# A change to a kernel

A Trainium2 kernel in raw Bass. Each change is traced through the code before it is run; then its result is given, and at the end why.

## The inputs

From the reference program:

~~~python
kernel_name = 'mk_flamingo_gated_d2_seqx_r8_8a50b4'
~~~

The reference program's inputs, by name, type and shape:

~~~text
x: float32 [8, 128, 128]
ctx_1024: float32 [8, 128, 128]
mask_Bx1xSxS2_ik1: int32 [8, 1, 128, 128]
mask_BxS2_if1: int32 [8, 128]
g_xattn: float32 [2]
g_ffn: float32 [2]
L0_xattn_w_out: float32 [128, 128]
L0_xattn_b_out: float32 [128]
L0_ffn_gate_w1: float32 [128, 128]
L0_ffn_gate_b1: float32 [128]
L0_ffn_gate_w2: float32 [8, 128]
L0_ffn_gate_b2: float32 [8]
L0_ffn_W1: float32 [512, 128]
L0_ffn_b1: float32 [512]
L0_ffn_W2: float32 [128, 512]
L0_ffn_b2: float32 [128]
L0_ffn_TW1: float32 [8, 512, 128]
L0_ffn_Tb1: float32 [8, 512]
L0_ffn_TW2: float32 [8, 128, 512]
L0_ffn_Tb2: float32 [8, 128]
L1_xattn_Wq_w: float32 [128, 128]
L1_xattn_Wq_b: float32 [128]
L1_xattn_Wk_w: float32 [128, 128]
L1_xattn_Wk_b: float32 [128]
L1_xattn_Wv_w: float32 [128, 128]
L1_xattn_Wv_b: float32 [128]
L1_ffn_w_router: float32 [16, 128]
L1_ffn_gate_up_proj: float32 [16, 128, 512]
L1_ffn_down_proj: float32 [16, 256, 128]
L1_ffn_w_gate: float32 [256, 128]
L1_ffn_w_up: float32 [256, 128]
L1_ffn_w_down: float32 [128, 256]
~~~

## The kernel

This version passes the check below. Parts that the changes do not touch are left out, as marked.

~~~python
from contextlib import ExitStack
import concourse.bass as bass
from concourse import mybir
ALU = mybir.AluOpType
ACT = mybir.ActivationFunctionType
F32 = mybir.dt.float32
BF16 = mybir.dt.bfloat16
I32 = mybir.dt.int32
U32 = mybir.dt.uint32
X = mybir.AxisListType.X
P = 128
MASKED_L0 = -1.0e22
MASKED_L1 = -1.0e30
EPS = 1e-5
LN_EXP_SET = "natural_log_exp_and_others"
EXP_SET = "exp_and_others"
NO_TOKEN = 1 << 20
def flamingo_gated_blocks(nc, a, out):
    B, S, D = a["x"].shape
    HEADS = 16
    HD = D // HEADS
    E0, F0, _ = a["L0_ffn_TW1"].shape
    FC = F0 // P
    RO = P // E0
    E1, _, F1X2 = a["L1_ffn_gate_up_proj"].shape
    F1 = F1X2 // 2
    C1 = F1 // P
    assert S == P and D == P and B == 8 and HD * HEADS == D
    SCALE = float(D) ** -0.5
    HG = 4
    HB = HD + 1
    VAL_STEP = P + HB
    UB = HEADS // HG
    UNITS = UB * B
    TILES = B * S // P + E1 - 1
    MAX_INNER = (TILES - 2) // 4
    MIN_INNER = 2
    LOADED = 4 * MAX_INNER + 5
    ROW = D + 1
    RECORD = ROW + D
    ctx = ExitStack()
    with ctx:
        def sb(name, shape, dt=F32):
            return ctx.enter_context(nc.sbuf_tensor(name, shape, dt))
        def ps(name, n=1):
            return ctx.enter_context(nc.psum_tensor(name, [P, 512 * n], F32))
        score_banks = [ps(f"bank{i}") for i in range(3)]
        pair_T = ps("pair_T", 2)
        bank = score_banks + [pair_T[:, 0:512], pair_T[:, 512:1024]] + [ps(f"bank{i}") for i in range(5, 8)]
        sorted_rows = nc.dram_tensor("sorted_rows", (LOADED * P, RECORD), F32, kind="Internal").ap()
        x = sb("x", [P, B, D])
# ... lines 52 to 73 left out
        tw1 = sb("tw1", [P, F0 // RO, D])
        tw2 = sb("tw2", [P, D // RO, F0])
        gate_up = sb("gate_up", [P, E1, 2 * F1])
        down = sb("down", [P, E1, C1, D])
        ident = sb("ident", [P, P])
        ident_b = sb("ident_b", [P, P], BF16)
        before = sb("before", [P, P], BF16)
# ... lines 81 to 87 left out
        empty_row = sb("empty_row", [P, RECORD])
# ... lines 89 to 106 left out
        probsT = [keys2[:, HG * (2 + 2 * i):HG * (4 + 2 * i), :] for i in range(2)]
# ... lines 108 to 150 left out
        silu_g = [tail[:, 2 + 2 * i:4 + 2 * i, :].rearrange("p c t -> p (c t)") for i in range(2)]
        act_T = [tail[:, 6 + 2 * i:8 + 2 * i, :] for i in range(2)]
        y_out = [tail[:, 10 + i, :] for i in range(4)]
        w_tile = [tail[:, 14 + 4 * i:18 + 4 * i, :] for i in range(2)]
        sorted_in = early[:, :, :].rearrange("p c t -> p (c t)")[:, 0:LOADED * ROW].rearrange("p (t r) -> p t r", r=ROW)
        LOADS = [(0, 2), (2, 5), (5, LOADED)]
        acc_in = keys2
        ACC_LOADS = [(0, 2), (2, 6), (6, LOADED)]
        OUT_BANKS = (7, 2, 3, 6)
        SHARED = [(0, 0, 0, 1), (1, 0, 2, 3), (0, 1, 4, 5), (1, 1, 0, 1)]
        xs_in = [sb(f"xs_in{i}", [P, D]) for i in range(2)]
        token_of = [sb(f"token_of{i}", [P, 1], I32) for i in range(4)]
        names = """gates_loaded x_loaded0 x_loaded1 x_loaded2 c_loaded0 c_loaded1 c_loaded2 mask_loaded0 mask_loaded1 mask_turned0 mask_turned1 w_loaded small_loaded tw1_loaded tw2_loaded experts_loaded
            vector_step scalar_step pool_step
            ident_made consts_bf16 consts_made eps_made empty_made heads_made spread_made tanh_made
            bq_scaled wout_scaled x_plus_bout vh_scaled pad_copied pad_made mask_made
            var_ready rstd_ready rstd1_ready xn_written rows_T rows_T_out_v rows_T_out_s
            pre_ready pre_out_v pre_out_s keys_made vals_made
            scores max_made probs_made probs_T probs_T_out heads_out heads_T_out heads_back o_normed o_T o_T_out
            projected x1_made xn2_made xn2_T xn2_T_out gate_hidden gate_summed
            gate_out g_made g_spread g_mixed mb1_made g_rows_made mixed mixed_out hidden gelu_made ffn_out x2_made
            var3_ready rstd3_ready xn3_made xn3_T xn3_T_out q_ready q_out scores1 max1_made probs1 rden1_made probs1_T probs1_T_out
            attn1 x3_made var4_ready rstd4_ready xn4_made xn4_T xn4_T_out
            logits logit_max_made exp_made score_made one_hot_made ranks slots_made tiles_made rows_scaled rows_filled rows_sorted
            acc_loaded0 acc_loaded1 acc_loaded2
            shared_hidden shared_silu shared_act shared_out acc_made
            tiles_loaded0 tiles_loaded1 tiles_loaded2 tile_copied w_copied tile_T tile_T_out tile_gate tile_up tile_silu tile_act
            tile_y y_ready last_scattered fours_scattered scatter_begun y_scattered0 y_scattered1 y_scattered2 y_scattered3""".split()
        sem = {n: ctx.enter_context(nc.semaphore(n)) for n in names}
        y_scattered = [sem[f"y_scattered{i}"] for i in range(4)]
        block = ctx.enter_context(nc.Block())
        def as_row(v):
            return v.rearrange("(a d) -> a d", a=1)
        def as_col(v):
            return v.rearrange("(d a) -> d a", a=1)
        def vals_data(i):
            return vals[i][:, :].rearrange("p (g x) -> p g x", x=VAL_STEP)[:, :, 0:P].rearrange("p g (h e) -> p g h e", e=32)
        def vals_window(i, g, h):
            at = (g // 2) * 2 * VAL_STEP + (g % 2) * P + 32 * h
            return vals[i][:, at:at + 32]
        def heads_in(i):
            return bank[i][:, 0:2 * P].rearrange("p (k h e) -> p k h e", k=2, e=32)[:, :, :, 0:2 * HB].rearrange(
                "p k h (j e) -> p k j h e", e=HB)
        def in_bank(i, n=4):
            return bank[i][:, 0:n * P].rearrange("p (b t) -> p b t", t=P)
        PAIRS = UNITS // 2
        END = PAIRS + 5
        GROUPS = [(-1, "cT", 0, 3, "s"), (-1, "cT", 1, 4, "s"), (-1, "xn", 0, 1, "v"),
# ... lines 199 to 203 left out
        PARTS = [(0, 1), (1, 4), (4, 8)]
        W_GROUPS = [(0, 2), (2, 4), (4, 8), (8, 12), (12, 16), (16, 19)]
        def group(what, j):
            return [g[1:3] for g in GROUPS].index((what, j))
        def pre_emptied(what, j):
            n = group(what, j)
            e = GROUPS[n][4]
            return sem["pre_out_" + e], sum(g[4] == e for g in GROUPS[:n + 1])
        def groups_at(s, engine=None):
            return [(n, *g[1:]) for n, g in enumerate(GROUPS) if g[0] == s and engine in (None, g[4])]
        def chain_row(p, offset):
            b, r = divmod(p - offset, 2)
            return b if r == 0 and 0 <= b < B else None
        HEADS_AT, BACK_AT, OUT_AT, GATE_AT = 3, 4, 5, 6
        def score_bank(u):
            return 6 if u == 3 else u % 3 if u < 3 else (u - 1) % 3
        STEPS = END
        @block.sync
        def _(sp):
            def load(dst, src, s, **kw):
                sp.dma_start(dst, src, **kw).then_inc(sem[s], 16)
            def load_x(i):
                rows = slice(*PARTS[i])
                load(x[:, rows, :], a["x"][rows].rearrange("b s d -> s b d"), f"x_loaded{i}")
            def load_mask(h):
                rows = slice(4 * h, 4 * h + 4)
                load(mask_i[:, rows, :], a["mask_Bx1xSxS2_ik1"][rows].rearrange("b o s k -> s (b o) k"),
                     f"mask_loaded{h}")
            load_x(0)
            load_mask(0)
            load_x(1)
            load_x(2)
            load_mask(1)
            for slot, name in ((WO, "L0_xattn_w_out"), (GW1, "L0_ffn_gate_w1"), (WK, "L1_xattn_Wk_w"),
                               (WV, "L1_xattn_Wv_w"), (WQ, "L1_xattn_Wq_w")):
                load(w_raw[:, slot, :], a[name], "w_loaded")
            for slot, name, n in ((W1, "L0_ffn_W1", FC), (WG, "L1_ffn_w_gate", C1), (WU, "L1_ffn_w_up", C1)):
                load(w_raw[:, slot:slot + n, :], a[name].rearrange("(c f) h -> f c h", c=n), "w_loaded")
            load(w_raw[:, W2:W2 + FC, :], a["L0_ffn_W2"].rearrange("h (c f) -> h c f", c=FC), "w_loaded")
            load(w_raw[:, WD:WD + C1, :], a["L1_ffn_w_down"].rearrange("h (c f) -> h c f", c=C1), "w_loaded")
            load(w_small[0:E0, 0, :], a["L0_ffn_gate_w2"], "w_loaded")
            load(w_small[0:E1, 1, :], a["L1_ffn_w_router"], "w_loaded")
            load(b_out[:], as_row(a["L0_xattn_b_out"]).partition_broadcast(P), "small_loaded")
            load(b_v[:], as_row(a["L1_xattn_Wv_b"]).partition_broadcast(P), "small_loaded")
            for dst, name in ((b_g1, "L0_ffn_gate_b1"), (b_q, "L1_xattn_Wq_b"), (b_k, "L1_xattn_Wk_b"),
                              (b_g2, "L0_ffn_gate_b2")):
                load(dst[:], as_col(a[name]), "small_loaded")
            load(b_1[:], a["L0_ffn_b1"].rearrange("(c f) -> f c", c=FC), "small_loaded", allow_slow_non_contiguous=True)
            load(tb1[:], a["L0_ffn_Tb1"], "small_loaded")
            load(tb2[0:E0, :], a["L0_ffn_Tb2"], "small_loaded")
            load(tb2[E0:E0 + 1, :], as_row(a["L0_ffn_b2"]), "small_loaded")
            load(pad_i, a["mask_BxS2_if1"].rearrange("(o b) k -> o b k", o=1).partition_broadcast(P), "small_loaded")
            sp.wait_ge(sem["mask_made"], 2)
            load(mask_next[32:P, 4:8, :], mask_b[0:P - 32, 4:8, :], "mask_turned1")
            load(mask_next[0:32, 4:8, :], mask_b[P - 32:P, 4:8, :], "mask_turned1")
            for e in range(E0):
                load(tw1[RO * e:RO * e + RO, :, :], a["L0_ffn_TW1"][e].rearrange("(q r) h -> r q h", r=RO), "tw1_loaded")
            for e in range(E0):
                load(tw2[RO * e:RO * e + RO, :, :], a["L0_ffn_TW2"][e].rearrange("(q r) f -> r q f", r=RO), "tw2_loaded")
            load(gate_up[:], a["L1_ffn_gate_up_proj"].rearrange("e h f -> h e f"), "experts_loaded")
            load(down[:], a["L1_ffn_down_proj"].rearrange("e (c f) h -> f e c h", c=C1), "experts_loaded")
            sp.wait_ge(sem["empty_made"], 3)
            load(sorted_rows.rearrange("(t p) r -> p t r", p=P),
                 empty_row[:, :].unsqueeze(1).to_broadcast([P, LOADED, RECORD]), "rows_filled")
            sp.wait_ge(sem["rows_sorted"], 16 * B)
            for i in range(len(LOADS)):
                lo, hi = LOADS[i]
                load(sorted_in[:, lo:hi, :], sorted_rows[lo * P:hi * P, 0:ROW].rearrange("(t p) r -> p t r", p=P),
                     f"tiles_loaded{i}")
                lo, hi = ACC_LOADS[i]
                load(acc_in[:, lo:hi, :], sorted_rows[lo * P:hi * P, ROW:RECORD].rearrange("(t p) d -> p t d", p=P),
                     f"acc_loaded{i}")
            sp.wait_ge(sem["tiles_made"], 1)
            inner = sp.value_load(inner_i[0:1, 0:1], min_val=MIN_INNER, max_val=MAX_INNER)
            for slot in y_scattered:
                sp.wait_ge(slot, 16 * inner + 16)
            sp.sem_inc(sem["fours_scattered"], 1)
            sp.wait_ge(sem["last_scattered"], 16)
        @block.gpsimd
        def _(pool):
            steps = [0]
            def step(i):
                steps[0] += 1
                i.then_inc(sem["pool_step"], 1)
                pool.wait_ge(sem["pool_step"], steps[0])
# ... lines 289 to 301 left out
            def make_vals(b):
                if b >= 2:
                    pool.wait_ge(sem["heads_out"], UB * (b - 1))
                pool.tensor_copy(vals_data(b % 2)[:, :, :, 0:HD], c[:, b, :].rearrange("p (g h d) -> p g h d", h=HG, d=HD)
                                 ).then_inc(sem["vals_made"], 1)
            def make_keys(b):
                pool.wait_ge(*pre_emptied("cT", 1 + b // 4))
                if b >= 2:
                    pool.wait_ge(sem["scores"], UB * (b - 1))
                pool.tensor_tensor(keys[b % 2], cT[:, b:b + 1, :].to_broadcast([P, HG, P]),
                                   quad_of[:, :].unsqueeze(2).to_broadcast([P, HG, P]), ALU.mult
                                   ).then_inc(sem["keys_made"], 1)
            def make_rstd(b):
                pool.wait_ge(sem["var_ready"], b + 4)
                step(pool.tensor_tensor(var_ln[:, b:b + 1], mv[:, 1, b, 1:2], eps[:], ALU.add))
                pool.tensor_tensor(rstd[:, 1, b:b + 1], var_ln[:, b:b + 1], minus_half[:], ALU.pow
                                   ).then_inc(sem["rstd1_ready"], 1)
            def first_rstd(i):
                lo, hi = PARTS[i]
                pool.wait_ge(sem["var_ready"], i + 1)
                step(pool.tensor_tensor(var_ln[:, lo:hi], mv[:, 0, lo:hi, 1], eps[:, :].to_broadcast([P, hi - lo]), ALU.add))
                pool.tensor_tensor(rstd[:, 0, lo:hi], var_ln[:, lo:hi], minus_half[:, :].to_broadcast([P, hi - lo]), ALU.pow
                                   ).then_inc(sem["rstd_ready"], 1)
            first_rstd(0)
            pool.wait_ge(sem["c_loaded0"], 16)
            make_vals(0)
            first_rstd(1)
            pool.wait_ge(sem["heads_made"], 1)
            make_keys(1)
            pool.wait_ge(sem["c_loaded1"], 16)
            make_vals(1)
            pool.wait_ge(sem["mask_loaded1"], 16)
            pool.wait_ge(sem["mask_made"], 1)
            pool.tensor_scalar(mask_b[:, 4:8, :], mask_i[:, 4:8, :], 0.0, MASKED_L0, ALU.is_equal, ALU.mult
# ... lines 336 to 338 left out
            pool.wait_ge(sem["tanh_made"], 1)
            pool.wait_ge(sem["small_loaded"], 11 * 16)
            step(pool.tensor_scalar(b_out[:], b_out[:], tgate[:, 0:1], None, ALU.mult))
            pool.tensor_scalar(b_q[:], b_q[:], SCALE, None, ALU.mult).then_inc(sem["bq_scaled"], 1)
# ... lines 343 to 370 left out
            make_rstd(1)
            pool.wait_ge(sem["c_loaded2"], 16)
            make_vals(4)
            pool.memset(empty_row[:, 0:D], 0.0).then_inc(sem["empty_made"], 1)
            pool.memset(empty_row[:, ROW:RECORD], 0.0).then_inc(sem["empty_made"], 1)
            pool.iota(empty_row[:, D:ROW].bitcast(I32), [[0, 1]], base=NO_TOKEN, channel_multiplier=0
                      ).then_inc(sem["empty_made"], 1)
# ... lines 378 to 380 left out
                make_keys(b)
                make_rstd(b - 3)
                make_vals(b)
            for b in range(B - 3, B):
                make_rstd(b)
            pool.wait_ge(*pre_emptied("v", 1))
            pool.tensor_scalar(vh[:], vh[:], tgate[:, 1:2], None, ALU.mult).then_inc(sem["vh_scaled"], 1)
            pool.wait_ge(sem["g_made"], 1)
            pool.wait_ge(sem["consts_made"], 3)
            pool.tensor_copy(g_rows[0:E0, :, :], gT[:, :].unsqueeze(2).to_broadcast([E0, B, P])
                             ).then_inc(sem["g_rows_made"], 1)
            pool.wait_ge(sem["slots_made"], 1)
            pool.wait_ge(sem["rows_filled"], 16)
            for b in range(B):
                pool.wait_ge(sem["rows_scaled"], b + 1)
                pool.wait_ge(sem["acc_made"], b + 1)
                pool.indirect_dma_start(
                    out=sorted_rows, in_=x_rows[:, b, :], in_offset=None,
                    out_offset=bass.IndirectOffsetOnAxis(ap=slot_i[:, b:b + 1].bitcast(U32), axis=0)
                ).then_inc(sem["rows_sorted"], 16)
            pool.wait_ge(sem["tiles_made"], 1)
            inner = pool.value_load(inner_i[0:1, 0:1], min_val=MIN_INNER, max_val=MAX_INNER)
            def scatter_rows(k, t, done=None):
                pool.wait_ge(sem["y_ready"], 2 * t + 2)
                pool.sem_inc(sem["scatter_begun"], 1)
                pool.indirect_dma_start(
                    out=out.rearrange("b s d -> (b s) d"), in_=y_out[k], in_offset=None, bounds_check=B * S - 1,
                    oob_is_err=False,
                    out_offset=bass.IndirectOffsetOnAxis(ap=token_of[k][:, 0:1].bitcast(U32), axis=0)
                ).then_inc(done or y_scattered[k], 16)
# ... lines 411 to 417 left out
        def _(act):
            A = nc.scalar.activation
            steps = [0]
            def step(i):
                steps[0] += 1
                i.then_inc(sem["scalar_step"], 1)
                act.wait_ge(sem["scalar_step"], steps[0])
            def inv_std(n, rows, done):
                step(A(var_ln[:, rows], mv[:, n, rows, 1], ACT.Ln, bias=eps[:, 0:1]))
                A(rstd[:, n, rows], var_ln[:, rows], ACT.Exp, scale=-0.5).then_inc(sem[done], 1)
            for i, (lo, hi) in enumerate(PARTS):
                act.dma_start(c[:, lo:hi, :], a["ctx_1024"][lo:hi].rearrange("b s d -> s b d")).then_inc(sem[f"c_loaded{i}"], 16)
            act.dma_start(gates[:, 0:2], as_row(a["g_xattn"]).partition_broadcast(P)).then_inc(sem["gates_loaded"], 16)
            act.dma_start(gates[:, 2:4], as_row(a["g_ffn"]).partition_broadcast(P)).then_inc(sem["gates_loaded"], 16)
            nc.scalar.preload_act_table_set(EXP_SET)
            def empty_groups(s):
                for n, what, j, at, e in groups_at(s, "s"):
                    act.wait_ge(sem["pre_ready"], n + 1)
                    if what == "k":
                        act.wait_ge(sem["small_loaded"], 11 * 16)
                        i = A(kT[:, 4 * j:4 * j + 4, :], in_bank(at), ACT.Identity, bias=b_k[:, 0:1])
                    elif what == "cT":
# ... lines 440 to 449 left out
            act.wait_ge(sem["mask_made"], 1)
            act.dma_start(mask_next[32:P, 0:4, :], mask_b[0:P - 32, 0:4, :]).then_inc(sem["mask_turned0"], 16)
            act.dma_start(mask_next[0:32, 0:4, :], mask_b[P - 32:P, 0:4, :]).then_inc(sem["mask_turned0"], 16)
            def exps(u):
                act.wait_ge(sem["max_made"], u + 1)
                if u >= 4:
                    act.wait_ge(sem["probs_T"], u - 3)
                for h in range(HG):
                    i = A(probs[u % 4][:, h, :], bank[score_bank(u)][:, h * P:(h + 1) * P], ACT.Exp, bias=neg_max[:, u, h:h + 1])
                i.then_inc(sem["probs_made"], 1)
            for p in range(STEPS):
                b = chain_row(p, OUT_AT)
                if b is not None:
                    act.wait_ge(sem["o_T"], b + 1)
                    A(oT[:], bank[6][:, 2 * P:3 * P], ACT.Copy).then_inc(sem["o_T_out"], 1)
                b = chain_row(p, GATE_AT)
                if b is not None:
                    act.wait_ge(sem["xn2_T"], b + 1)
                    A(xnT[:, b, :], bank[7][:, 0:P], ACT.Copy).then_inc(sem["xn2_T_out"], 1)
                if p < PAIRS:
                    exps(2 * p)
                b = chain_row(p, GATE_AT)
                if b is not None:
                    act.wait_ge(sem["gate_hidden"], b + 1)
                    A(relu_out[:], bank[7][:, P:2 * P], ACT.Relu, bias=b_g1[:, 0:1], accum_out=h_sum[:, b:b + 1]
                      ).then_inc(sem["gate_summed"], 1)
                    act.wait_ge(sem["gate_summed"], b + 1)
                b = chain_row(p, HEADS_AT)
                if b is not None:
                    act.wait_ge(sem["heads_out"], UB * (b + 1))
                    if b >= 1:
                        act.wait_ge(sem["heads_back"], b)
                    A(o_headsT[:], in_bank(5, 2), ACT.Copy).then_inc(sem["heads_T_out"], 1)
                if p < PAIRS:
                    exps(2 * p + 1)
                if p == 0:
                    act.wait_ge(sem["gates_loaded"], 32)
                    A(tgate[:], gates[:], ACT.Tanh).then_inc(sem["tanh_made"], 1)
                empty_groups(p)
            act.wait_ge(sem["gate_out"], 1)
            A(gT[:], bank[2][0:E0, 0:B], ACT.Identity, scale=1.0 / S, bias=b_g2[:, 0:1]).then_inc(sem["g_made"], 1)
            nc.scalar.preload_act_table_set("gelu_apprx_tanh_and_others")
            act.wait_ge(sem["mb1_made"], 1)
            for b in range(B):
                act.wait_ge(sem["hidden"], b + 1)
                for f in range(FC):
# ... lines 496 to 499 left out
            for s in range(B + 6):
# ... lines 501 to 516 left out
                if 3 <= s < B + 3:
                    b = s - 3
                    act.wait_ge(sem["probs1_T"], b + 1)
                    if b >= 2:
                        act.wait_ge(sem["attn1"], b - 1)
                    A(p1T[b % 2][:], bank[6][:, 0:P], ACT.Copy).then_inc(sem["probs1_T_out"], 1)
                if 1 <= s < B + 1:
                    b = s - 1
                    act.wait_ge(sem["xn3_T"], b + 1)
                    A(xnT[:, b, :], bank[2 + b % 2][:, 0:P], ACT.Copy).then_inc(sem["xn3_T_out"], 1)
                if s < B:
                    act.wait_ge(sem["var3_ready"], s + 1)
                    inv_std(2, slice(s, s + 1), "rstd3_ready")
                if 6 <= s:
                    b = s - 6
                    act.wait_ge(sem["xn4_T"], b + 1)
                    A(xnT[:, b, :], bank[7][:, 0:P], ACT.Copy).then_inc(sem["xn4_T_out"], 1)
            act.wait_ge(sem["logit_max_made"], 1)
            A(score[:], logit_max[:], ACT.Exp, scale=-1.0).then_inc(sem["exp_made"], 1)
            def shared_silu(i):
                act.wait_ge(sem["shared_hidden"], 2 * i + 1)
                A(silu_sh[i], bank[SHARED[i][2]][:], ACT.Silu).then_inc(sem["shared_silu"], 1)
            def scale_rows(lo, hi):
                for b in range(lo, hi):
                    A(x_rows[:, b, 0:D], xn[:, b, :], ACT.Copy, scale=score[:, b:b + 1]).then_inc(sem["rows_scaled"], 1)
            shared_silu(0)
            shared_silu(1)
            act.wait_ge(sem["score_made"], 1)
            scale_rows(0, 4)
            shared_silu(2)
            scale_rows(4, B)
            shared_silu(3)
            act.wait_ge(sem["tiles_made"], 1)
            inner = act.value_load(inner_i[0:1, 0:1], min_val=MIN_INNER, max_val=MAX_INNER)
            def tile_T_out(k, t):
                act.wait_ge(sem["tile_T"], t + 1)
                A(xs_T[k % 2], bank[k % 2][:, 0:P], ACT.Copy).then_inc(sem["tile_T_out"], 1)
            def w_copy(k, t, e):
                if t is not None:
                    act.wait_ge(sem["tile_up"], t - 1)
                A(w_tile[k % 2].rearrange("p c f -> p (c f)"),
                  gate_up[:, bass.ds(e, 1), :].rearrange("p a f -> p (a f)"), ACT.Copy).then_inc(sem["w_copied"], 1)
            def tile_silu(k, t):
                act.wait_ge(sem["tile_gate"], t + 1)
                A(silu_g[k % 2], bank[2 + k % 2][:, 0:F1], ACT.Silu).then_inc(sem["tile_silu"], 1)
            def experts_of(t, n):
                _, e = nc.values_load_multi_w_load_instructions(
                    tile_expert[0:1, bass.ds(t, n)], engines=(mybir.EngineType.Activation,), min_val=0, max_val=E1 - 1,
                    skip_runtime_bounds_check_because="a count, and clamped to the last expert where it is computed")
                return e
            def four(i, n=4):
                e = experts_of(4 * i + 3, n)
                for k in range(n):
                    t = 4 * i + k
                    w_copy(k + 3, t + 3, e[k])
                    tile_T_out(k + 3, t + 3)
                    tile_silu(k + 2, t + 2)
            act.wait_ge(sem["experts_loaded"], 32)
            e = experts_of(0, 3)
            w_copy(0, None, e[0])
            w_copy(1, None, e[1])
            tile_T_out(0, 0)
            tile_T_out(1, 1)
            tile_silu(0, 0)
            w_copy(2, 2, e[2])
            tile_T_out(2, 2)
            tile_silu(1, 1)
            four(0)
            with act.Fori(1, inner) as i:
                four(i)
# ... lines 587 to 589 left out
        def _(v):
            steps = [0]
            def step(i):
                steps[0] += 1
                i.then_inc(sem["vector_step"], 1)
                v.wait_ge(sem["vector_step"], steps[0])
            def row_stats(n, b):
                step(v.bn_stats(stats[:, b, :], x[:, b, :]))
                return v.bn_aggr(mv[:, n, b, :], stats[:, b, :])
            def normed(n, b, done):
                v.tensor_scalar(xn[:, b, :], x[:, b, :], mv[:, n, b, 0:1], rstd[:, n, b:b + 1],
                                ALU.subtract, ALU.mult).then_inc(sem[done], 1)
# ... lines 602 to 611 left out
            def first_stats(j):
                v.wait_ge(sem[f"x_loaded{j}"], 16)
                for b in range(*PARTS[j]):
                    i = v.bn_stats(stats[:, b, :], x[:, b, :])
                step(i)
                for b in range(*PARTS[j]):
                    i = v.bn_aggr(mv[:, 0, b, :], stats[:, b, :])
                i.then_inc(sem["var_ready"], 1)
            def make_mask():
                v.wait_ge(sem["mask_loaded0"], 16)
                v.tensor_scalar(mask_b[:, 0:4, :], mask_i[:, 0:4, :], 0.0, MASKED_L0, ALU.is_equal, ALU.mult
                                ).then_inc(sem["mask_made"], 1)
            def first_normed(j):
                v.wait_ge(sem["rstd_ready"], j + 1)
                for b in range(*PARTS[j]):
                    normed(0, b, "xn_written")
            def empty_groups(s):
                for n, what, j, at, e in groups_at(s, "v"):
# ... lines 630 to 634 left out
                    elif what == "k":
                        v.wait_ge(sem["small_loaded"], 11 * 16)
                        i = v.tensor_scalar(kT[:, rows, :], in_bank(at), b_k[:, 0:1], None, ALU.add)
                    elif what == "v":
                        v.wait_ge(sem["small_loaded"], 11 * 16)
                        i = v.tensor_tensor(vh[:, rows, :], in_bank(at), b_v[:, :].unsqueeze(1).to_broadcast([P, 4, D]),
                                            ALU.add)
# ... lines 642 to 651 left out
            v.tensor_tensor(keys[0], bank[3][:, 0:P].unsqueeze(1).to_broadcast([P, HG, P]),
                            quad_of[:, :].unsqueeze(2).to_broadcast([P, HG, P]), ALU.mult).then_inc(sem["keys_made"], 1)
            first_normed(0)
            make_mask()
            empty_groups(-1)
            first_stats(1)
            for p in range(STEPS):
                if p < PAIRS:
                    for u in (2 * p, 2 * p + 1):
                        v.wait_ge(sem["scores"], u + 1)
                        v.tensor_reduce(neg_max[:, u, :], in_bank(score_bank(u)), X, ALU.max, negate=True).then_inc(sem["max_made"], 1)
                        if u == 2:
                            empty_groups(0.5)
                b = chain_row(p, BACK_AT)
                if b is not None:
                    heads = heads_in(6)
                    v.wait_ge(sem["heads_back"], b + 1)
                    step(v.reciprocal(rden[:, b, :].rearrange("p (k j h) -> p k j h", k=2, h=HG), heads[:, :, :, :, HD]))
                    if b >= 2:
                        v.wait_ge(sem["o_T"], b - 1)
                    for k in range(2):
                        half = slice(2 * HG * k, 2 * HG * k + 2 * HG)
                        i = v.tensor_tensor(o_rows[b % 2][:, half, :].rearrange("p (j h) d -> p j h d", h=HG),
                                            heads[:, k, :, :, 0:HD],
                                            rden[:, b, half].rearrange("p (j h) -> p j h", h=HG).unsqueeze(3).to_broadcast(
                                                [P, 2, HG, HD]), ALU.mult)
                    i.then_inc(sem["o_normed"], 1)
                b = chain_row(p, OUT_AT)
                if b is not None:
                    v.wait_ge(sem["projected"], b + 1)
                    v.wait_ge(sem["x_plus_bout"], 1)
                    v.tensor_tensor(x[:, b, :], bank[7][:, P:2 * P], x[:, b, :], ALU.add).then_inc(sem["x1_made"], 1)
                    v.wait_ge(sem["x1_made"], b + 1)
                    row_stats(1, b).then_inc(sem["var_ready"], 1)
                if 1 <= p < PAIRS + 1:
                    q = p - 1
                    v.wait_ge(sem["probs_T"], 2 * q + 2)
                    if q >= 2:
                        v.wait_ge(sem["heads_out"], 2 * q - 2)
                    v.tensor_copy(probsT[q % 2].rearrange("p h t -> p (h t)"), pair_T[:]).then_inc(sem["probs_T_out"], 1)
                b = chain_row(p, OUT_AT)
                if b is not None:
                    v.wait_ge(sem["rstd1_ready"], b + 1)
                    normed(1, b, "xn2_made")
                if p == 0:
                    first_normed(1)
                if p == 2:
                    first_stats(2)
                if p == 3:
                    first_normed(2)
                empty_groups(p)
            v.wait_ge(sem["g_spread"], 1)
            step(v.tensor_copy(g_col[:], bank[2][:, 16:16 + B]))
            v.tensor_tensor(g_mix[:], g_col[:, :].unsqueeze(2).to_broadcast([P, B, RO]),
                            same_row[:, :].unsqueeze(1).to_broadcast([P, B, RO]), ALU.mult).then_inc(sem["g_mixed"], 1)
            v.wait_ge(sem["g_spread"], 2)
            v.tensor_tensor(mb1[:], bank[7][:, 0:FC * B].rearrange("p (c b) -> p c b", b=B),
                            b_1[:, :].unsqueeze(2).to_broadcast([P, FC, B]), ALU.add).then_inc(sem["mb1_made"], 1)
            w1_rows = w_t[:, W1:W1 + FC, :].rearrange("p c (q r) -> p (c q) r", r=RO)
            for m in range(16):
# ... lines 712 to 722 left out
            for s in range(B + 6):
# ... lines 724 to 753 left out
                if 4 <= s < B + 4:
                    b = s - 4
                    v.wait_ge(sem["x3_made"], b + 1)
                    row_stats(3, b).then_inc(sem["var4_ready"], 1)
            v.wait_ge(sem["logits"], 1)
            v.wait_ge(sem["consts_made"], 8)
            logits = bank[7][:, P:P + B * E1].rearrange("p (b e) -> p b e", e=E1)
            experts = expert_no[:, :].unsqueeze(1).to_broadcast([P, B, E1])
            v.tensor_reduce(logit_max[:], logits, X, ALU.max).then_inc(sem["logit_max_made"], 1)
            v.wait_ge(sem["logit_max_made"], 1)
            step(v.tensor_tensor(tmp_be[:], logits, logit_max[:, :].unsqueeze(2).to_broadcast([P, B, E1]), ALU.is_equal))
            step(v.scalar_tensor_tensor(out=tmp_be[:], in0=tmp_be[:], scalar=-float(E1), in1=experts, op0=ALU.mult, op1=ALU.add))
            step(v.tensor_reduce(choice[:], tmp_be[:], X, ALU.min))
            choices = choice[:, :].unsqueeze(2).to_broadcast([P, B, E1])
            numbers = expert_low[:, :].unsqueeze(1).to_broadcast([P, B, E1])
            v.tensor_tensor(one_hot_b[:], numbers, choices, ALU.is_equal).then_inc(sem["one_hot_made"], 1)
            v.tensor_tensor(one_hot[:], numbers, choices, ALU.is_equal).then_inc(sem["vector_step"], 1)
            steps[0] += 1
            v.wait_ge(sem["exp_made"], 1)
            step(v.tensor_scalar(score[:], score[:], 1.0, None, ALU.add))
            v.reciprocal(score[:], score[:]).then_inc(sem["score_made"], 1)
            def shared_act(i):
                f, h, gate_bank, up_bank = SHARED[i]
                v.wait_ge(sem["shared_hidden"], 2 * i + 2)
                v.wait_ge(sem["shared_silu"], i + 1)
                v.tensor_tensor(sharedT[:, f, 4 * h:4 * h + 4, :].rearrange("p b t -> p (b t)"),
                                bank[up_bank][:], silu_sh[i], ALU.mult).then_inc(sem["shared_act"], 1)
            def add_shared(b):
                v.wait_ge(sem["shared_out"], b + 1)
                v.scalar_tensor_tensor(out=x_rows[:, b, ROW:RECORD], in0=bank[OUT_BANKS[b % 4]][:, 0:P],
                                       scalar=tgate[:, 3:4], in1=x[:, b, :], op0=ALU.mult, op1=ALU.add
                                       ).then_inc(sem["acc_made"], 1)
            shared_act(0)
            v.wait_ge(sem["ranks"], 1)
            step(v.tensor_scalar(tiles_i[:], bank[6][:, 256:256 + E1], float(P - 1), None, ALU.add))
            step(v.tensor_scalar(tiles_i[:], tiles_i[:], 7, None, ALU.logical_shift_right))
# ... lines 790 to 796 left out
            with nc.allow_low_precision("whole numbers"):
                v.tensor_reduce(slot_i[:], tmp_be[:], X, ALU.add).then_inc(sem["slots_made"], 1)
            for b in range(4):
                add_shared(b)
# ... lines 801 to 809 left out
            step(v.tensor_scalar(inner_i[:], end_tile[:, E1 - 1:E1], -2.0, float(4 * MIN_INNER), ALU.add, ALU.max))
            v.tensor_scalar(inner_i[:], inner_i[:], 2, None, ALU.logical_shift_right).then_inc(sem["tiles_made"], 1)
            v.wait_ge(sem["tiles_made"], 1)
            inner = v.value_load(inner_i[0:1, 0:1], min_val=MIN_INNER, max_val=MAX_INNER)
            def tile_copy(k, t, first=False):
                if not first:
                    v.wait_ge(sem["tile_T"], t - 1)
                v.tensor_copy(xs_in[k % 2][:], sorted_in[:, bass.ds(t, 1), 0:D].rearrange("p a d -> p (a d)")
                              ).then_inc(sem["tile_copied"], 1)
            def tile_act(k, t):
                v.wait_ge(sem["tile_silu"], t + 1)
                v.wait_ge(sem["tile_up"], t + 1)
                v.tensor_tensor(act_T[k % 2].rearrange("p c t -> p (c t)"), bank[4 + k % 2][:, 0:F1], silu_g[k % 2],
                                ALU.mult).then_inc(sem["tile_act"], 1)
            def y_scaled(k, t, scattered):
                if scattered is not None:
                    v.wait_ge(y_scattered[k], scattered)
                v.tensor_copy(token_of[k][:], sorted_in[:, bass.ds(t, 1), D:ROW].rearrange("p a d -> p (a d)").bitcast(I32)).then_inc(sem["y_ready"], 1)
                v.wait_ge(sem["tile_y"], t + 1)
                v.scalar_tensor_tensor(out=y_out[k], in0=bank[6 + k % 2][:, 0:P], scalar=tgate[:, 3:4],
                                       in1=acc_in[:, bass.ds(t, 1), :].rearrange("p a d -> p (a d)"),
                                       op0=ALU.mult, op1=ALU.add).then_inc(sem["y_ready"], 1)
# ... lines 832 to 858 left out
        def _(pe):
            mm = pe.matmul
            def transpose(to, rows):
                n = rows.shape[0]
                return pe.transpose(to, rows, ident[0:n, 0:n])
            def col(i, n=1):
                return slice(i * P, (i + n) * P)
            BUSY = {("cT", 0): 6, ("cT", 1): 1, ("xn", 0): 3}
            def keep_busy(n):
                for _ in range(n):
                    mm(bank[2][:, 0:P], ident[:], ident[:], start=True, stop=True)
            def run_groups(s):
                for n, what, j, at, e in groups_at(s):
# ... lines 872 to 875 left out
                    if at < 7 and s > 0:
                        if before_it and before_it[-1][0] > 0:
                            pe.wait_ge(*pre_emptied(*before_it[-1][1:3]))
                        else:
                            pe.wait_ge(sem["probs_made"], UNITS)
                    to = bank[at]
                    if what == "cT":
# ... lines 883 to 889 left out
                    elif what == "w":
                        pe.wait_ge(sem["w_loaded"], 12 * 16)
                        lo, hi = W_GROUPS[j]
                        for m in range(hi - lo):
# ... lines 894 to 908 left out
            pe.wait_ge(sem["consts_bf16"], 1)
            def scores(p):
                b = p // 2
                if p == B:
                    pe.wait_ge(*pre_emptied("xn", 2))
                    pe.wait_ge(sem["mask_turned1"], 32)
                if p == 2:
                    pe.wait_ge(*pre_emptied("xn", 1))
                    pe.wait_ge(sem["mask_turned0"], 32)
                for u in (2 * p, 2 * p + 1):
                    if u >= 4:
                        pe.wait_ge(sem["probs_made"], u - 2 if u > 6 else u - 3)
                    if p < 2:
                        mm(bank[score_bank(u)][:], ident_b[:], mask_b[:, b:b + 1, :].to_broadcast([P, HG, P]), start=True, stop=False)
                        continue
                    turn, mask = ((0, mask_b), (1, mask_next))[u % 2]
                    for j in range(4):
                        to = slice(32 * j, 32 * j + 32)
                        at = slice(32 * ((j + turn) % 4), 32 * ((j + turn) % 4) + 32)
                        mm(bank[score_bank(u)][to, :], ident_b[at, at], mask[at, b:b + 1, :].to_broadcast([32, HG, P]),
                           start=True, stop=False)
                pe.wait_ge(sem["keys_made"], b + 1)
                for u in (2 * p, 2 * p + 1):
                    rows = slice(32 * (u % UB), 32 * (u % UB) + 32)
                    mm(bank[score_bank(u)][:], xnT[rows, b, :], keys[b % 2][rows, :, :], start=False, stop=True
                       ).then_inc(sem["scores"], 1)
            def probs_transposed(q):
                if q == 0:
                    pe.wait_ge(*pre_emptied("cT", 1))
                else:
                    pe.wait_ge(sem["probs_T_out"], q)
                for u in (2 * q, 2 * q + 1):
                    pe.wait_ge(sem["probs_made"], u + 1)
                    for h in range(HG):
                        n = transpose(bank[3 + u % 2][:, col(h)], probs[u % 4][:, h, :])
                    n.then_inc(sem["probs_T"], 1)
            def values(q):
                b, k = divmod(q, 2)
                pe.wait_ge(sem["probs_T_out"], q + 1)
                pe.wait_ge(sem["vals_made"], b + 1)
                if q == 0:
                    pe.wait_ge(*pre_emptied("cT", 2))
                if k == 0 and b >= 1:
                    pe.wait_ge(sem["heads_T_out"], b)
                for j in range(2):
                    for h in range(HG):
                        n = mm(bank[5][32 * h:32 * h + 32, col(k)], vals_window(b % 2, 2 * k + j, h),
                               probsT[q % 2][:, HG * j + h, :], start=(j == 0), stop=(j == 1))
                    n.then_inc(sem["heads_out"], 1)
            for p in range(STEPS):
                if p < PAIRS:
                    scores(p)
                if p == 1:
                    run_groups(0.5)
                b = chain_row(p, OUT_AT)
                if b is not None:
                    pe.wait_ge(sem["o_normed"], b + 1)
                    transpose(bank[6][:, col(2)], o_rows[b % 2][:, :, :].rearrange("p h d -> p (h d)")
                              ).then_inc(sem["o_T"], 1)
                b = chain_row(p, BACK_AT)
                if b is not None:
                    pe.wait_ge(sem["heads_T_out"], b + 1)
                    if b == 0:
                        pe.wait_ge(sem["probs_made"], 4)
                    else:
                        pe.wait_ge(sem["o_T_out"], b)
                    for k in range(2):
                        n = transpose(bank[6][:, col(k)], o_headsT[:, k, :])
                    n.then_inc(sem["heads_back"], 1)
                b = chain_row(p, GATE_AT)
                if b is not None:
# ... lines 980 to 984 left out
                if b is not None:
                    pe.wait_ge(sem["o_T_out"], b + 1)
                    pe.wait_ge(sem["wout_scaled"], 1)
                    if b == 0:
# ... lines 989 to 997 left out
                    values(p - 2)
                run_groups(p)
            pe.wait_ge(*pre_emptied("w", 3))
            pe.wait_ge(sem["gate_summed"], B)
            mm(bank[2][0:E0, 0:B], gate2T[:], h_sum[:], start=True, stop=True).then_inc(sem["gate_out"], 1)
            pe.wait_ge(sem["g_made"], 1)
            mm(bank[2][:, 16:16 + B], spread[:], gT[:], start=True, stop=True).then_inc(sem["g_spread"], 1)
            for f in range(FC):
                n = mm(bank[7][:, f * B:(f + 1) * B], tb1[:, col(f)], gT[:], start=True, stop=True)
            n.then_inc(sem["g_spread"], 1)
            pe.wait_ge(*pre_emptied("w", 3))
            pe.wait_ge(sem["g_mixed"], 1)
            pe.wait_ge(sem["tw1_loaded"], 16 * E0)
            pe.wait_ge(sem["tw2_loaded"], 16 * E0)
            def mix(m):
                if m >= 4:
                    pe.wait_ge(sem["mixed_out"], m - 3)
                for j in range(4):
                    f, h = divmod(m - 8, 2)
                    w = tw1[:, 4 * m + j, :] if m < 8 else tw2[:, 4 * h + j, col(f)]
                    n = mm(bank[3 + m % 4][:, col(j)], w, g_mix[:], start=True, stop=True)
                n.then_inc(sem["mixed"], 1)
            for m in range(10):
                mix(m)
            pe.wait_ge(*pre_emptied("w", 5))
            pe.wait_ge(sem["mixed_out"], 8)
# ... lines 1024 to 1036 left out
            def shared_part(w, h, at):
                mm(bank[at][:], w_t[:, w, :], xnT[:, 4 * h:4 * h + 4, :], start=True, stop=True
                   ).then_inc(sem["shared_hidden"], 1)
            for s in range(B + 8):
# ... lines 1041 to 1048 left out
                if 8 <= s:
# ... lines 1050 to 1052 left out
                    if b == B - 1:
                        n.then_inc(sem["logits"], 1)
                if 4 <= s < B + 4:
                    b = s - 4
# ... lines 1057 to 1092 left out
            def shared(i):
                f, h, gate_bank, up_bank = SHARED[i]
                for w, at in ((WG, gate_bank), (WU, up_bank)):
                    shared_part(w + f, h, at)
            pe.wait_ge(sem["q_out"], B)
            shared_part(WG + 1, 0, 2)
            pe.wait_ge(sem["one_hot_made"], 1)
            pe.wait_ge(sem["consts_bf16"], 3)
            mm(bank[6][:, P:P + B * E1], before[:], one_hot_b[:], start=True, stop=False, skip_group_check=True)
# ... lines 1102 to 1105 left out
            for b in range(B):
                n = mm(bank[6][:, 256:256 + E1], ones_b[:], one_hot_b[:, b, :], start=False, stop=(b == B - 1),
                       skip_group_check=True)
            n.then_inc(sem["ranks"], 1)
            def shared_down(h):
                for b in range(4 * h, 4 * h + 4):
                    if b == 3:
                        pe.wait_ge(sem["slots_made"], 1)
                    if b >= 4:
                        pe.wait_ge(sem["acc_made"], b - 3)
                    for f in range(C1):
                        n = mm(bank[OUT_BANKS[b % 4]][:, 0:P], sharedT[:, f, b, :], w_t[:, WD + f, :],
                               start=(f == 0), stop=(f == C1 - 1))
                    n.then_inc(sem["shared_out"], 1)
            shared_part(WU + 1, 0, 3)
            shared(2)
            pe.wait_ge(sem["shared_act"], 2)
            shared_down(0)
            shared(3)
            pe.wait_ge(sem["shared_act"], 4)
            shared_down(1)
            for _ in range(9):
                mm(bank[0][:], ident[:], w_t[:, WG:WG + 4, :], start=True, stop=True)
            pe.wait_ge(sem["experts_loaded"], 32)
            pe.wait_ge(sem["acc_made"], B)
            pe.wait_ge(sem["tiles_made"], 1)
            inner = pe.value_load(inner_i[0:1, 0:1], min_val=MIN_INNER, max_val=MAX_INNER)
            def experts_of(t, n):
                _, e = nc.values_load_multi_w_load_instructions(
                    tile_expert[0:1, bass.ds(t, n)], engines=(mybir.EngineType.PE,), min_val=0, max_val=E1 - 1,
                    skip_runtime_bounds_check_because="a count, and clamped to the last expert where it is computed")
                return e
            def tile_transpose(k, t):
                pe.wait_ge(sem["tile_copied"], t + 1)
                transpose(bank[k % 2][:, 0:P], xs_in[k % 2][:]).then_inc(sem["tile_T"], 1)
            def tile_hidden(k, t):
                pe.wait_ge(sem["tile_T_out"], t + 1)
                pe.wait_ge(sem["w_copied"], t + 1)
                for at, half, done in ((2, 0, "tile_gate"), (4, C1, "tile_up")):
                    for f in range(C1):
                        n = mm(bank[at + k % 2][:, col(f)], w_tile[k % 2][:, half + f, :], xs_T[k % 2], start=True, stop=True)
                    n.then_inc(sem[done], 1)
            def tile_down(k, t, e, first=False):
                pe.wait_ge(sem["tile_act"], t + 1)
                if not first:
                    pe.wait_ge(sem["y_ready"], 2 * t)
                for f in range(C1):
                    n = mm(bank[6 + k % 2][:, 0:P], act_T[k % 2][:, f, :],
                           down[:, bass.ds(e, 1), f, :].rearrange("p a h -> p (a h)"), start=(f == 0), stop=(f == C1 - 1))
                n.then_inc(sem["tile_y"], 1)
# ... lines 1156 to 1160 left out
            def four(i, first=False, last=False):
                e = experts_of(4 * i, 5 if last else 4)
                for k in range(4):
                    t = 4 * i + k
                    tile_down(k, t, e[k], first and k == 0)
                    if not last or k < 2:
                        tile_transpose(k + 3, t + 3)
                    if not last or k < 3:
                        tile_hidden(k + 2, t + 2)
                if last:
                    tile_down(0, t + 1, e[4])
# ... lines 1172 to 1175 left out
_INS = ['x', 'ctx_1024', 'mask_Bx1xSxS2_ik1', 'mask_BxS2_if1', 'g_xattn', 'g_ffn', 'L0_xattn_w_out', 'L0_xattn_b_out',
# ... lines 1177 to 1180 left out
def kernel(**inputs):
# ... lines 1182 to 1187 left out
    for name in _INS:
        arr = _np.ascontiguousarray(inputs[name])
        arrays[f"in_{name}"] = arr
        args[name] = nc.dram_tensor(f"in_{name}", arr.shape, _mybir.dt.from_np(arr.dtype), kind="ExternalInput").ap()
    out = nc.dram_tensor("out_x", inputs["x"].shape, _mybir.dt.float32, kind="ExternalOutput").ap()
# ... lines 1193 to 1196 left out
~~~

## The check

Each version is built for the chip and then run in the instruction-level simulator with its race detector on. The run must end, and the outputs must be finite and agree with the reference within bounds. A version can fail by a data race, a semaphore race, a deadlock, NaN or inf, wrong values, a read of memory that it has not written, or a refusal by the build. The simulator fills memory that was never written with NaN and refuses most reads of bytes that still belong to an earlier tile.

## Change 1, to the kernel above

~~~diff
--- before.py
+++ after.py
@@ -166,7 +166,7 @@
             bq_scaled wout_scaled x_plus_bout vh_scaled pad_copied pad_made mask_made
             var_ready rstd_ready rstd1_ready xn_written rows_T rows_T_out_v rows_T_out_s
             pre_ready pre_out_v pre_out_s keys_made vals_made
-            scores max_made probs_made probs_T probs_T_out heads_out heads_T_out heads_back o_normed o_T o_T_out
+            scores max_made probs_made probs_T probs_T_part probs_T_out heads_out heads_T_out heads_back o_normed o_T o_T_out
             projected x1_made xn2_made xn2_T xn2_T_out gate_hidden gate_summed
             gate_out g_made g_spread g_mixed mb1_made g_rows_made mixed mixed_out hidden gelu_made ffn_out x2_made
             var3_ready rstd3_ready xn3_made xn3_T xn3_T_out q_ready q_out scores1 max1_made probs1 rden1_made probs1_T probs1_T_out
@@ -480,6 +480,12 @@
                     if b >= 1:
                         act.wait_ge(sem["heads_back"], b)
                     A(o_headsT[:], in_bank(5, 2), ACT.Copy).then_inc(sem["heads_T_out"], 1)
+                if 1 <= p < PAIRS + 1:
+                    q = p - 1
+                    act.wait_ge(sem["probs_T"], 2 * q + 1)
+                    if q >= 2:
+                        act.wait_ge(sem["heads_out"], 2 * q - 2)
+                    A(probsT[q % 2].rearrange("p h t -> p (h t)")[:, 0:256], pair_T[:, 0:256], ACT.Copy).then_inc(sem["probs_T_part"], 1)
                 if p < PAIRS:
                     exps(2 * p + 1)
                 if p == 0:
@@ -688,7 +694,7 @@
                     v.wait_ge(sem["probs_T"], 2 * q + 2)
                     if q >= 2:
                         v.wait_ge(sem["heads_out"], 2 * q - 2)
-                    v.tensor_copy(probsT[q % 2].rearrange("p h t -> p (h t)"), pair_T[:]).then_inc(sem["probs_T_out"], 1)
+                    v.tensor_copy(probsT[q % 2].rearrange("p h t -> p (h t)")[:, 256:1024], pair_T[:, 256:1024]).then_inc(sem["probs_T_out"], 1)
                 b = chain_row(p, OUT_AT)
                 if b is not None:
                     v.wait_ge(sem["rstd1_ready"], b + 1)
@@ -937,6 +943,7 @@
                     pe.wait_ge(*pre_emptied("cT", 1))
                 else:
                     pe.wait_ge(sem["probs_T_out"], q)
+                    pe.wait_ge(sem["probs_T_part"], q)
                 for u in (2 * q, 2 * q + 1):
                     pe.wait_ge(sem["probs_made"], u + 1)
                     for h in range(HG):
@@ -945,6 +952,7 @@
             def values(q):
                 b, k = divmod(q, 2)
                 pe.wait_ge(sem["probs_T_out"], q + 1)
+                pe.wait_ge(sem["probs_T_part"], q + 1)
                 pe.wait_ge(sem["vals_made"], b + 1)
                 if q == 0:
                     pe.wait_ge(*pre_emptied("cT", 2))
~~~

### Trace

1. The hunks, in order:
 - The names string gains semaphore `probs_T_part`.
 - ScalarE gains, at steps 1 to PAIRS, a Copy of `pair_T[:, 0:256]` into the first 256 columns of `probsT[q % 2]`, between `exps(2 * p)` and `exps(2 * p + 1)`. It waits on `probs_T` and `heads_out`.
 - VectorE's copy shrinks to columns 256:1024.
 - `probs_transposed(q)` waits `probs_T_part >= q` when q > 0.
 - `values(q)` waits `probs_T_part >= q + 1`.

2. Geometry. UB = 16/4 = 4, UNITS = 32, PAIRS = 16. `pair_T` is `ps("pair_T", 2)`, which is 1024 fp32 columns or two banks, aliased as `bank[3]` (0:512) and `bank[4]` (512:1024). ScalarE's 0:256 lies in bank 3. VectorE's 256:1024 covers the second half of bank 3 and all of bank 4. Both use all 128 partitions, so the columns are disjoint but bank 3 is shared in all four quadrants.

3. Does ScalarE read before the transposes land? PE writes `bank[3 + u % 2]` for u = 2q, then 2q+1, with one increment each on the last transpose. For q = 0, `probs_T >= 1` means u = 0 is complete in bank 3; for q = 7 it is 15, for q = 15 it is 31. PE may still be writing bank 4 for u = 2q+1, which ScalarE does not touch. The RAW order holds.

4. Are the bytes of `probsT` safe? `values(q-2)` read this slot last. Each `values` adds 2 to `heads_out`, so `2 * q - 2` means `values(0)..values(q-2)` are done: q = 2 gives 2, q = 15 gives 28. Both halves are awaited in `values(q)`, and the next transposes wait for q increments of both. WAR and RAW close here. One in-order engine alone increments `probs_T_part`, and each wait names the exact count reached, so no semaphore ambiguity appears.

5. Can the new wait deadlock? At step p, q = p-1, ScalarE needs u = 2p-2 transposed. That takes `probs_made >= 2p-1`, supplied by `exps(2p-2)` in step p-1. For q > 0 it also takes `probs_T_part >= q`, from the preceding step. `scores(p)` asks for at most `probs_made` 2p-1 (u = 2p+1 > 6), also already given. `heads_out` needs `values(q-2)`, which PE issues at step p-1. The call to `probs_transposed` and parts of `run_groups` and `empty_groups` are left out; the printed counts contain no cycle.

6. Operand legality: a ScalarE read of PSUM into SBUF is allowed, with 256 columns on both sides. `probsT` is a view of `keys2`, which also takes rows of the F32 `sorted_rows`, consistent with fp32. Copy belongs to every activation table set.

7. Are the two engines' accesses to bank 3 ordered? VectorE waits `probs_T >= 2 * q + 2`, then `heads_out`, then reads 256:1024. ScalarE waits `probs_T >= 2 * q + 1`, then the same `heads_out`. Neither waits for the other's completion semaphore.

8. Does an indirect path order them? VectorE's q copy would need something ScalarE produces after its q copy. `probs_T = 2q+2` depends on `exps(2q+1) = exps(2p-1)`, issued in step p-1, before the new Copy. For p = 1: ScalarE runs exps(0), exps(1), then `exps(2)`, then the Copy; VectorE's q = 0 copy needs only exps(0), exps(1) and the two score maxima for u = 2 and 3. The u = 3 maximum uses bank 6 and needs no later ScalarE work. Conversely, the Copy needs `max_made >= 3` through `exps(2)`, which precedes VectorE's copy in its program. No edge runs either way.

9. Same at p = 8: `exps(16)` follows max 17, and VectorE takes max 18 and goes to its q = 7 copy, while ScalarE goes to its own. At p = 16, q = 15, no exps or maxima remain; both wait on 31 and 32 only. The reads can overlap on each trip.

10. Do disjoint columns or reads on both sides excuse this? The Trainium skill's PSUM page says they do not: ScalarE-read with VectorE-read on one bank and quadrant raised PSUM_COLLISION, with the same bytes or disjoint columns alike, and guards must be by bank × quadrant. The first possible meeting is q = 0.

11. Weighing: data order, counts and slot reuse are sound for `probsT`. The fault is the split inside bank 3, which leaves two engines unordered on one bank from the first pair onwards. The forecast is a PSUM bank conflict, reported as a race; the remaining doubt is whether the detector counts read against read.

Verdict before the run: it fails with a data race (chance of passing: 14 in 100).

### Result

The version failed with a data race.

~~~text
PsumBankConflict: PSUM bank conflict (core 0): DVE READ(pair_T) and the earlier Activation READ(pair_T) both use PSUM bank 3, partitions 0-31, and nothing orders them: the earlier instruction is Activation instruction #24 and engine DVE is only synchronized with Activation instructions through #17.
Prior Instruction I-442 : ACT Activation wait:S[probs_T]>=1 out=[dt.float32@keys2_set+1024:[[4096, 128], [1, 256]]] in=[dt.float32@pair_T_set:[[1024, 128], [1, 256]], 0, 1, 0] func=ActivationFunctionType.Copy  update:S[probs_T_part]++1
Current Instruction I-1255 : DVE TensorCopy wait:S[probs_T]>=2 out=[dt.float32@keys2_set+1280:[[4096, 128], [1, 768]]] in=[dt.float32@pair_T_set+256:[[1024, 128], [1, 768]]]  update:S[probs_T_out]++1
~~~

## Trying a fix

Step 7 found it: DVE is synchronized with Activation only through #17, while the bank 3 read is #24, on `probs_T` 1 and 2. Moving the split to column 512 gives each engine one bank; the change's cut at 256 is the faulty line, in both copies.

~~~diff
--- before.py
+++ after.py
@@ -486,5 +486,5 @@
                     if q >= 2:
                         act.wait_ge(sem["heads_out"], 2 * q - 2)
-                    A(probsT[q % 2].rearrange("p h t -> p (h t)")[:, 0:256], pair_T[:, 0:256], ACT.Copy).then_inc(sem["probs_T_part"], 1)
+                    A(probsT[q % 2].rearrange("p h t -> p (h t)")[:, 0:512], pair_T[:, 0:512], ACT.Copy).then_inc(sem["probs_T_part"], 1)
                 if p < PAIRS:
                     exps(2 * p + 1)
@@ -695,5 +695,5 @@
                     if q >= 2:
                         v.wait_ge(sem["heads_out"], 2 * q - 2)
-                    v.tensor_copy(probsT[q % 2].rearrange("p h t -> p (h t)")[:, 256:1024], pair_T[:, 256:1024]).then_inc(sem["probs_T_out"], 1)
+                    v.tensor_copy(probsT[q % 2].rearrange("p h t -> p (h t)")[:, 512:1024], pair_T[:, 512:1024]).then_inc(sem["probs_T_out"], 1)
                 b = chain_row(p, OUT_AT)
                 if b is not None:
~~~

ScalarE now reads only bank 3, complete at `probs_T >= 2 * q + 1`, and VectorE only bank 4. PE waits for both copies before the next transposes and before `values(q)`, so reuse and coverage of all 1024 columns hold. No wait is added, so no cycle appears. The remaining risk is a left-out group or a later user of these banks that leaned on the old single copy. Chance of passing: 88 in 100.

The patched version passed the check.

The run confirms that a cut at column 512 passes, with all of the change's waits kept; no chip run was made. The patch cures the fault: each evacuation copy reads its own bank, so the two may still overlap, and no order is added. It gives up only the quarter share, since ScalarE now copies 512 columns instead of 256. The worry about a left-out group or later user was a guess, and nothing was reported there.

## Why change 1 failed

The deciding rule is the one in the Trainium skill's page on PSUM: ScalarE and VectorE on one bank and quadrant need an order between them, even for two reads of disjoint columns. Before the change, one VectorE copy of `pair_T[:]` emptied both banks, so no second reader existed. On a chip, overlapping reads raise PSUM_COLLISION, end with status 1004 and mostly return wrong data.

The trace in hindsight. Steps 7 and 8 decided it, and step 10 supplied the rule. Step 9 is false at p = 16: "both wait on 31 and 32 only". Both engines also wait `heads_out >= 28`, as step 4 itself counts, and before its copy VectorE waits `heads_back >= 7`, since `chain_row(16, 4)` is 6. Neither wait orders the two reads against each other. Step 8's "needs only" leaves out `pre_emptied("cT", 1)`, which `probs_transposed(0)` also waits for. The Copy itself waits for that transpose, so this ScalarE work comes before the Copy and the conclusion stands.

The first result settles step 11's doubt, because the message reports READ against READ. It also confirms step 8 for q = 0, where the left-out parts of `empty_groups` and `run_groups` could have added an order. The patched version keeps every wait of the change and ran to its end, which bears out step 5's absence of a deadlock and step 4's slot reuse. That the unpatched reads were unordered on later trips as well was not shown by a run.

To carry over. When a PSUM evacuation is split between ScalarE and VectorE, check that the two reads lie in different banks or in different 32-partition quadrants, or that one is ordered after the other's completion. Disjoint columns do not suffice, even for two reads.
